# A change to a kernel

A Trainium2 kernel in raw Bass. Each change is traced through the code before it is run; then its result is given, and at the end why.

## The inputs

From the reference program:

~~~python
kernel_name = 'mk_seq_preln_d1_jaxref_r8_752ed8'
~~~

The reference program's inputs, by name, type and shape:

~~~text
L0_attn_x: float32 [8, 512, 128]
L0_attn_W_spec: float32 [128, 128]
L0_attn_W_decay: float32 [128, 64]
L0_attn_b_decay: float32 [64]
L0_attn_freqs: float32 [64]
L0_attn_W_out: float32 [128, 128]
L0_ffn_w_q: float32 [128, 2048]
L0_ffn_bn_gamma: float32 [2048]
L0_ffn_bn_beta: float32 [2048]
L0_ffn_keys: float32 [8, 32, 2, 128]
L0_ffn_down_embed: float32 [1024, 128]
L0_ffn_up_embed: float32 [1024, 128]
~~~

## The kernel

This version passes the check below. Parts that the changes do not touch are left out, as marked.

~~~python
from contextlib import ExitStack
import math
import concourse.bass as bass
from concourse import mybir
ALU = mybir.AluOpType
ACT = mybir.ActivationFunctionType
AX = mybir.AxisListType
F32 = mybir.dt.float32
F16 = mybir.dt.float16
U32 = mybir.dt.uint32
P = 128
D = 128
SEQ = 512
GROUPS = 8
TILES = SEQ // P
NTOK = GROUPS * SEQ
F = 64
H = 8
KD = 128
NK = 32
TOP = 8
HF = 2 * H
LO = 8
CH = TILES * H
COLS = SEQ // 2
EPS = 1e-5
ROUND = 1.5 * 2.0 ** 23
COARSE = 1.5 * 2.0 ** 10
WSCALE = 2.0 ** 14
# ... lines 30 to 32 left out
def wait(eng, sem, value):
    if isinstance(value, int) and value <= 0:
        return
    eng.wait_ge(sem, value)
class Chain:
    def __init__(self, eng, sem):
        self.eng, self.sem, self.n = eng, sem, 0
    def done(self, ins):
        ins.then_inc(self.sem, 1)
        self.n += 1
        return self.n
    def wait(self, n):
        self.eng.wait_ge(self.sem, n)
    def restart(self):
        if self.n:
            self.wait(self.n)
            self.eng.sem_clear(self.sem)
        self.n = 0
def touch(dve, sem, value, cell):
    wait(dve, sem, value)
# ... lines 53 to 63 left out
def active(s, lag):
    return not isinstance(s, int) or 0 <= s - lag < GROUPS
def build(nc, x, w_spec, w_decay, b_decay, freqs, w_out, w_q, bn_gamma, bn_beta, keys, down, up, out):
    with ExitStack() as whole:
        def sb(name, shape, dt=F32, ctx=whole):
            return ctx.enter_context(nc.sbuf_tensor(name, shape, dt))
        def sem(name):
            return whole.enter_context(nc.semaphore(name))
        banks = [whole.enter_context(nc.psum_tensor(f"bank{i}", [P, 512], F32)) for i in range(8)]
        x_sb = sb("x_sb", [P, NTOK])
        xn2T_all = sb("xn2T_all", [P, NTOK])
        ident = sb("ident", [P, P])
        ones = sb("ones", [P, P])
        eps_row = sb("eps_row", [P, TILES])
# ... lines 78 to 86 stand in the diff
                return sb(name, shape, dt, ctx)
            wq_sb = a("wq_sb", [P, HF * KD])
            keys_sb = a("keys_sb", [P, 2, 2, KD])
            down_sb = a("down_sb", [P, LO, D])
            gb_sb = a("gb_sb", [2 * HF, KD])
            wspec = a("wspec", [P, 2 * F])
            wswap = a("wswap", [P, 2 * F])
            wdec = a("wdec", [P, 2 * F])
            wout = a("wout", [P, D])
            woutsw = a("woutsw", [P, D])
            bdec = a("bdec", [P, 1])
            freq = a("freq", [P, 1])
            rates = a("rates", [P, 5])
            sgn = a("sgn", [P, 1])
            pos_t = a("pos_t", [P, SEQ])
            ph = a("ph", [P, 5, SEQ])
            cosT = a("cosT", [P, SEQ])
            sinT = a("sinT", [P, SEQ])
            st1 = a("st1", [P, 2, TILES, 6])
            mv1 = a("mv1", [P, 2, TILES, 2])
            rs1 = a("rs1", [P, 2, TILES])
            xn1 = a("xn1", [P, 2, SEQ])
            xn1T = a("xn1T", [P, 2, SEQ])
            decay = a("decay", [P, 2, SEQ])
            rot1 = a("rot1", [P, 2, SEQ])
            rot2 = a("rot2", [P, 2, SEQ])
            pin = a("pin", [P, 2, SEQ])
            state = a("state", [P, 2, SEQ])
            gcos = a("gcos", [P, 2, SEQ])
            gsin = a("gsin", [P, 2, SEQ])
            st2 = a("st2", [P, 2, TILES, 6])
            mv2 = a("mv2", [P, 2, TILES, 2])
            ve1 = a("ve1", [P, 2, TILES])
            ve2 = a("ve2", [P, 2, TILES])
            rs2 = a("rs2", [P, 2, TILES])
            xn2 = a("xn2", [P, 2, TILES, D + 1])
            zeros = a("zeros", [P, D + 1])
            wqT = a("wqT", [P, HF, P])
# ... lines 125 to 136 stand in the diff
            decay_done, rotated, pin_done, scanned = sem("decay_done"), sem("rotated"), sem("pin_done"), sem("scanned")
            rot_out, out_mm, x1_done = sem("rot_out"), sem("out_mm"), sem("x1_done")
            aggr2, rstd2, xn2_done = sem("aggr2"), sem("rstd2"), sem("xn2_done")
            xn2_psum, xn2T_done, gram_done = sem("xn2_psum"), sem("xn2T_done"), sem("gram_done")
            pool_chain, dve_chain = sem("pool_chain"), sem("dve_chain")
            late_mm, late_ev = sem("late_mm"), sem("late_ev")
            tp1, spec_u, spec_s, dec_p, out_p, tp2, gram_p, late_p = banks
            with nc.Block() as block:
# ... lines 145 to 157 stand in the diff
                    for dst, src in ((gb_sb[0:HF, :], bn_gamma.rearrange("(j k) -> j k", k=KD)),
                                     (gb_sb[HF:2 * HF, :], bn_beta.rearrange("(j k) -> j k", k=KD)),
                                     (keys_sb[:, :, :, :], keys.rearrange("(a h) k p d -> (h k) a p d", a=2)),
                                     (down_sb[:, :, :], down.rearrange("(c l) d -> c l d", l=LO)),
# ... lines 162 to 168 stand in the diff
                    pool.memset(eps_row[:, :], EPS)
                    pool.iota(pos_t[:, :], pattern=[[1, SEQ]], base=0, channel_multiplier=0,
                              allow_small_or_imprecise_dtypes=True).then_inc(tables, 1)
                    pool.memset(zeros[:, :], 0.0)
                    pool.memset(ones[:, :], 1.0)
                    pool.memset(xn2[:, :, :, D:D + 1], 1.0).then_inc(consts, 1)
# ... lines 175 to 180 stand in the diff
                            wait(pool, aggr1, g + 1)
                            chain.wait(chain.done(pool.tensor_tensor(ve1[:, q, :], mv1[:, q, :, 1], eps_row[:, :], ALU.add)))
                            pool.tensor_tensor(rs1[:, q, :], ve1[:, q, :], half_pow[:, 0:TILES], ALU.pow).then_inc(rstd1, 1)
                        if active(s, 1):
                            wait(pool, rotated, g1 + 1)
                            wait(pool, scanned, g1 - 1)
                            pool.tensor_tensor(pin[:, r, :], rot1[:, r, :], rot2[:, r, :], ALU.add).then_inc(pin_done, 1)
                        if active(s, 2):
                            wait(pool, aggr2, g2 + 1)
# ... lines 190 to 221 stand in the diff
                                    dst, src = wqT[:, 4 * n:4 * n + 4, :], late_p[:, :].rearrange("p (j d) -> p j d", d=P)
                                elif n < 6:
                                    dst = keysT[:, (n - 4) * H:(n - 3) * H, :]
                                    src = late_p[:, 0:H * NK].rearrange("p (h k) -> p h k", k=NK)
                                else:
                                    dst, src = downT[:, 4 * (n - 6):4 * (n - 5), :], late_p[:, :].rearrange("p (j d) -> p j d", d=P)
                                act.copy(dst, src).then_inc(late_ev, 1)
                            act.wait_ge(late_mm, 9)
                            act.copy(gbT[:, :], late_p[:, 0:2 * HF]).then_inc(late_ev, 1)
                    steps(act, 3, body)
                @block.vector
                def _(dve):
                    done = [0]
                    def then(ins):
                        ins.then_inc(table_step, 1)
                        done[0] += 1
# ... lines 238 to 261 stand in the diff
                            return x_sb[:, bass.ds(group * SEQ + c * P, P)]
                        if active(s, 0):
                            if isinstance(s, int):
                                dve.wait_ge(x_first, 16)
                            else:
# ... lines 267 to 285 stand in the diff
                                              x_sb[:, bass.ds(g2 * SEQ, SEQ)], ALU.add).then_inc(x1_done, 1)
                            touch(dve, x1_done, g2 + 1, idle[:, 2 * TILES + q:2 * TILES + q + 1])
                            for c in range(TILES):
                                ins = dve.bn_stats(st2[:, q, c, :], tile(g2, c))
                            chain.wait(chain.done(ins))
# ... lines 291 to 303 stand in the diff
                            wait(dve, rot_out, g1 - 1)
                            dve.tensor_tensor_scan(out=state[:, r, :], data0=decay[:, r, :], data1=pin[:, r, :],
                                                   initial=0.0, op0=ALU.mult, op1=ALU.add).then_inc(scanned, 1)
                        if active(s, 2):
                            wait(dve, rstd2, g2 + 1)
                            for c in range(TILES):
                                ins = dve.tensor_scalar(xn2[:, q, c, 0:D], tile(g2, c), mv2[:, q, c, 0:1],
                                                        rs2[:, q, c:c + 1], ALU.subtract, ALU.mult)
                            ins.then_inc(xn2_done, 1)
                        chain.restart()
                    chain = Chain(dve, dve_chain)
                    steps(dve, 3, body)
                @block.tensor
                def _(pe):
                    pe.wait_ge(consts, 2)
                    pe.matmul(gram_p[:, 0:P + 1], zeros[:, 0:P], zeros[:, :], start=True, stop=False)
                    def late_transposes():
                        pe.wait_ge(w_late, W_LATE)
                        for n in range(9):
                            if n:
                                pe.wait_ge(late_ev, n)
                            if n < 4:
                                for j in range(4):
                                    m = pe.transpose(late_p[:, j * P:(j + 1) * P], wq_sb[:, (4 * n + j) * KD:(4 * n + j + 1) * KD], ident[:, :])
                            elif n < 6:
                                for b in range(2):
                                    m = pe.transpose(late_p[:, b * P:(b + 1) * P], keys_sb[:, b, n - 4, :], ident[:, :])
                            elif n < 8:
                                for j in range(4):
                                    m = pe.transpose(late_p[:, j * P:(j + 1) * P], down_sb[:, 4 * (n - 6) + j, :], ident[:, :])
                            else:
                                m = pe.transpose(late_p[:, 0:2 * HF], gb_sb[:, :], ident[0:2 * HF, 0:2 * HF])
# ... lines 336 to 364 stand in the diff
                                pe.matmul(gram_p[:, 0:P + 1], xn2[:, q, c, 0:D], xn2[:, q, c, :], start=False, stop=False)
                            wait(pe, xn2T_done, g2)
# ... lines 367 to 377 stand in the diff
                    def then(ins):
                        ins.then_inc(fold, 1)
                        done[0] += 1
# ... lines 381 to 432 stand in the diff
            idx = a("idx", [P, 2, 2, CH, TOP])
            cand = a("cand", [P, CH, NP])
            ecand = a("ecand", [P, CH, NP])
            top = a("top", [P, CH, TOP])
            posu = a("posu", [P, 2, CH, TOP], U32)
            gap = a("gap", [P, 2, CH, TOP])
            ex = a("ex", [P, CH, TOP])
# ... lines 440 to 447 left out
            whi = a("whi", [P, COLS], F16)
            wlo = a("wlo", [P, COLS], F16)
            half_off = a("half_off", [P, 1])
            X = a("X", [P, P, COLS], F16)
            Yhi = a("Yhi", [P, 2 * LO, COLS], F16)
            Ylo = a("Ylo", [P, 2 * LO, COLS], F16)
            act_g = a("act_g", [P, LO, SEQ])
# ... lines 455 to 461 stand in the diff
            g_mm, g_ev, w_mm, w_ev, wg_done, up_mm = sem("g_mm"), sem("g_ev"), sem("w_mm"), sem("w_ev"), sem("wg_done"), sem("up_mm")
            axis_top, gap_done, exp_done, w_done = sem("axis_top"), sem("gap_done"), sem("exp_done"), sem("w_done")
            e_done, slots_mm = sem("e_done"), sem("slots_mm")
            built, fin = sem("built"), sem("fin")
            NB = 8
            TB = COLS // NB
            half_ready = sem("half_ready")
            with nc.Block() as block:
# ... lines 470 to 476 stand in the diff
                            wait(sp, fin, s - 2 + 1)
                            sp.dma_start(out[bass.ds(s - 2, 1)].rearrange("b (c p) d -> p (b c) d", p=P),
                                         ob[:, q, :].rearrange("p (c d) -> p c d", d=D)).then_inc(out_sent[q], 16)
                    steps(sp, 3, body)
                    for q in range(2):
# ... lines 482 to 488 stand in the diff
                            pe.wait_ge(xs_in[q], xs_count(s, q))
# ... lines 490 to 496 stand in the diff
                                pe.matmul(gp[l % 2][:, :], downT[:, l, :], xn2T_all[:, bass.ds(g2 * SEQ, SEQ)],
                                          start=True, stop=True).then_inc(g_mm, 1)
                            wait(pe, built, g2 + 1)
                            for b in range(NB):
                                wait(pe, w_ev, g2 * NB + max(b - 1, 0))
                                for t in range(b * TB, (b + 1) * TB):
                                    o = wp[b % 2][:, (t % TB) * 2 * LO:(t % TB + 1) * 2 * LO]
                                    pe.matmul(o, X[:, :, t], Yhi[:, :, t], start=True, stop=False)
                                    m = pe.matmul(o, X[:, :, t], Ylo[:, :, t], start=False, stop=True)
                                m.then_inc(w_mm, 1)
                            wait(pe, fin, g2)
                            for c in range(TILES):
                                wait(pe, wg_done, g2 * TILES + c + 1)
# ... lines 510 to 513 left out
                        if active(s, 1):
                            wait(pe, e_done, g1 + 1)
                            wait(pe, w_done, g1 + 1)
                            wait(pe, built, g1)
# ... lines 518 to 526 left out
                def _(act):
                    def body(s, q):
                        g, g2 = s, s - 2
                        if active(s, 0):
                            for c in range(TILES):
                                wait(act, sim_mm[c], g + 1)
                                wait(act, axis_top, g)
                                act.copy(sim[:, c, :, :], simp[c % 2][:, :].rearrange("p (j k) -> p j k", k=NK)).then_inc(sim_ev[c], 1)
                        if active(s, 2):
                            wait(act, wg_done, g2 * TILES)
                            for l in range(LO):
                                wait(act, g_mm, g2 * LO + l + 1)
                                act.activation(act_g[:, l, :], gp[l % 2][:, :], ACT.Gelu_apprx_tanh).then_inc(g_ev, 1)
                            wait(act, up_mm, g2)
                            for b in range(NB):
                                wait(act, w_mm, g2 * NB + b + 1)
                                t0 = (b * TB) % P
                                m2 = b * TB // P
                                dst = wsb[:, :, :].rearrange("p l (m r t) -> p m t r l", m=2, r=2)[:, m2, t0:t0 + TB, :, :]
                                act.copy(dst, wp[b % 2][:, :].rearrange("p (t r l) -> p t r l", r=2, l=LO)).then_inc(w_ev, 1)
                        if active(s, 0):
                            wait(act, gap_done, g + 1)
                            wait(act, w_done, g)
                            act.activation(ex[:, :, :], gap[:, q, :, :], ACT.Exp).then_inc(exp_done, 1)
                    steps(act, 3, body)
                @block.gpsimd
                def _(pool):
# ... lines 554 to 556 left out
                    def body(s, q):
                        g1, g2, r = s - 1, s - 2, 1 - q
                        if active(s, 1):
# ... lines 560 to 562 left out
                            for a0, a1, nb in AROWS:
# ... lines 564 to 567 left out
                                ins = pool.tensor_tensor(o, ia, ib, ALU.add)
# ... lines 569 to 571 left out
                            for c, (pa, pb) in enumerate(PAIRS):
# ... lines 573 to 576 left out
                                src = ecand[:, :, c:c + 1].to_broadcast([P, CH, n])
                                dst = eslot[:, :, :] if c == 0 else e
                                chain.wait(chain.done(pool.tensor_tensor(dst, e, src, ALU.mult)))
                                if c:
                                    ins = pool.tensor_tensor(eslot[:, :, k0:], eslot[:, :, k0:], e, ALU.add)
# ... lines 582 to 592 left out
                    chain = Chain(pool, pool_chain)
                    steps(pool, 3, body)
                @block.vector
                def _(dve):
                    dve.wait_ge(half_ready, 1)
                    chain = Chain(dve, dve_chain)
                    def body(s, q):
# ... lines 600 to 696 left out
~~~

## The check

Each version is built for the chip and then run in the instruction-level simulator with its race detector on. The run must end, and the outputs must be finite and agree with the reference within bounds. A version can fail by a data race, a semaphore race, a deadlock, NaN or inf, wrong values, a read of memory that it has not written, or a refusal by the build. The simulator fills memory that was never written with NaN and refuses most reads of bytes that still belong to an earlier tile. The race detector takes semaphore waits and drains, with what follows from them, as order. Queue order serves between TensorE's matmuls and transposes, except in the row-tile case below; on another engine it does not order a compute instruction's write after an earlier compute instruction's read, whatever the distance. It also counts as data races, when nothing orders them, two engines on one PSUM bank and 32-partition quadrant, reads included; two matmuls from different row tiles of one tiling mode into one bank and quadrant; and two Pool instructions in which different Q7 cores both read or both write the same 16 partitions, the cores being counted from each operand's start partition. A wait on an engine's compute instruction covers its earlier compute instructions. Most reads of SBUF or PSUM bytes last written under another tensor's name are refused, padding included.

## Change 1, to the kernel above

~~~diff
--- before.py
+++ after.py
@@ -78,9 +78,13 @@
         downT = sb("downT", [P, LO, P])
         up_sb = sb("up_sb", [P, LO, D])
         fold_M = sb("fold_M", [P, HF * NK])
-        fold_b = sb("fold_b", [1, HF * NK])
+        fold_b = sb("fold_b", [HF, HF * NK])
+        own_block = sb("own_block", [HF, HF * NK])
+        ident_w = sb("ident_w", [P, P])
+        xs = sb("xs", [P, 2, SEQ])
         idle = sb("idle", [1, 2 * (TILES + 1)])
         half_pow = sb("half_pow", [P, 16])
+        xs_in = [sem("xs_in0"), sem("xs_in1")]
         xr = x.rearrange("b (c p) d -> p (b c) d", p=P)
         with ExitStack() as ctx:
             def a(name, shape, dt=F32):
@@ -125,12 +129,12 @@
             keysT = a("keysT", [P, HF, NK])
             gbT = a("gbT", [P, 2 * HF])
             gram = a("gram", [P, P + 1])
-            prod = a("prod", [P, HF * KD])
-            stat = a("stat", [P, 6, HF])
+            prod = a("prod", [P, HF, P])
+            stat = a("stat", [P, 7, HF])
             normA = a("normA", [P, HF])
             normB = a("normB", [P, HF])
             keysA = a("keysA", [P, HF, NK])
-            x_first, x_rest, w_in, w_late = sem("x_first"), sem("x_rest"), sem("w_in"), sem("w_late")
+            x_first, x_rest, f_in, w_in, w_late = sem("x_first"), sem("x_rest"), sem("f_in"), sem("w_in"), sem("w_late")
             consts, tables, table_step, sines = sem("consts"), sem("tables"), sem("table_step"), sem("sines")
             aggr1, rstd1, xn1_done = sem("aggr1"), sem("rstd1"), sem("xn1_done")
             xn1_psum, xn1T_done, spec_mm, decay_mm = sem("xn1_psum"), sem("xn1T_done"), sem("spec_mm"), sem("decay_mm")
@@ -145,13 +149,8 @@
                 @block.sync
                 def _(sp):
                     sp.dma_start(x_sb[:, 0:2 * SEQ].rearrange("p (t d) -> p t d", d=D), xr[:, 0:2 * TILES, :]).then_inc(x_first, 16)
-                    for dst, src in ((freq[0:F, :], freqs.rearrange("(f a) -> f a", a=1)),
-                                     (freq[F:P, :], freqs.rearrange("(f a) -> f a", a=1)),
-                                     (bdec[0:F, :], b_decay.rearrange("(f a) -> f a", a=1)),
-                                     (bdec[F:P, :], b_decay.rearrange("(f a) -> f a", a=1)),
-                                     (wspec[:, :], w_spec), (wswap[:, 0:F], w_spec[:, F:2 * F]),
-                                     (wswap[:, F:2 * F], w_spec[:, 0:F]), (wdec[:, 0:F], w_decay),
-                                     (wdec[:, F:2 * F], w_decay), (wout[:, :], w_out),
+                    for dst, src in ((wspec[:, :], w_spec), (wswap[:, 0:F], w_spec[:, F:2 * F]),
+                                     (wswap[:, F:2 * F], w_spec[:, 0:F]), (wout[:, :], w_out),
                                      (woutsw[0:F, :], w_out[F:2 * F, :]), (woutsw[F:P, :], w_out[0:F, :])):
                         sp.dma_start(dst, src).then_inc(w_in, 16)
                     sp.dma_start(x_sb[:, 2 * SEQ:].rearrange("p (t d) -> p t d", d=D), xr[:, 2 * TILES:, :]).then_inc(x_rest, 16)
@@ -162,7 +161,8 @@
                                      (up_sb[:, :, :], up.rearrange("(c l) d -> c l d", l=LO)),
                                      (wq_sb[:, :], w_q)):
                         sp.dma_start(dst, src).then_inc(w_late, 16)
-                W_IN, W_LATE = 16 * 12, 16 * 6
+                TABLE_STEPS = 13
+                W_FREQ, W_IN, W_LATE = 16 * 2, 16 * 10, 16 * 6
                 @block.gpsimd
                 def _(pool):
                     pool.memset(half_pow[:, :], -0.5)
@@ -175,6 +175,11 @@
                     pool.wait_ge(consts, 1)
                     pool.affine_select(out=ident[:, :], in_=zeros[:, 0:P], compare_op=ALU.not_equal, fill=1.0,
                                        base=0, pattern=[[-1, P]], channel_multiplier=1).then_inc(consts, 1)
+                    pool.affine_select(out=ident_w[:, :], in_=zeros[:, 0:P], compare_op=ALU.not_equal, fill=WSCALE,
+                                       base=0, pattern=[[-1, P]], channel_multiplier=1)
+                    ob_ = own_block[:, :].rearrange("p (j k) -> p j k", k=NK)
+                    pool.affine_select(out=ob_, in_=ones[0:HF, 0:1].unsqueeze(2).to_broadcast([HF, HF, NK]), compare_op=ALU.is_equal,
+                                       fill=0.0, base=0, pattern=[[-1, HF], [0, NK]], channel_multiplier=1)
                     def body(s, q):
                         g, g1, g2, r = s, s - 1, s - 2, 1 - q
                         if active(s, 0):
@@ -190,32 +195,41 @@
                             chain.wait(chain.done(pool.tensor_tensor(ve2[:, q, :], mv2[:, q, :, 1], eps_row[:, :], ALU.add)))
                             pool.tensor_tensor(rs2[:, q, :], ve2[:, q, :], half_pow[:, 0:TILES], ALU.pow).then_inc(rstd2, 1)
                         if active(s, 1):
+                            if isinstance(s, int) and s == 1:
+                                pool.wait_ge(sines, 2)
                             wait(pool, scanned, g1 + 1)
                             wait(pool, out_mm, g1 - 1)
                             pool.tensor_tensor(gcos[:, r, :], state[:, r, :], cosT[:, :], ALU.mult)
                             pool.tensor_tensor(gsin[:, r, :], state[:, r, :], sinT[:, :], ALU.mult).then_inc(rot_out, 1)
                         chain.restart()
                     chain = Chain(pool, pool_chain)
-                    pool.wait_ge(sines, 2)
                     steps(pool, 3, body)
                 @block.scalar
                 def _(act):
-                    act.wait_ge(table_step, 16)
-                    act.activation(cosT[:, :], ph[:, 1, :], ACT.Sin, scale=6.2831850).then_inc(sines, 1)
-                    act.activation(sinT[:, :], ph[:, 2, :], ACT.Sin, scale=sgn[:, 0:1]).then_inc(sines, 1)
-                    def body(s, q):
-                        g, g2 = s, s - 2
+                    for dst, src, to in ((freq[0:F, :], freqs.rearrange("(f a) -> f a", a=1), f_in),
+                                         (freq[F:P, :], freqs.rearrange("(f a) -> f a", a=1), f_in),
+                                         (wdec[:, 0:F], w_decay, w_in), (wdec[:, F:2 * F], w_decay, w_in),
+                                         (bdec[0:F, :], b_decay.rearrange("(f a) -> f a", a=1), w_in),
+                                         (bdec[F:P, :], b_decay.rearrange("(f a) -> f a", a=1), w_in)):
+                        act.dma_start(dst, src).then_inc(to, 16)
+                    def body(s, q):
+                        g, g1, g2, r = s, s - 1, s - 2, 1 - q
+                        if isinstance(s, int) and s == 1:
+                            act.wait_ge(table_step, TABLE_STEPS)
+                            act.activation(cosT[:, :], ph[:, 1, :], ACT.Sin, scale=6.2831850).then_inc(sines, 1)
+                            act.activation(sinT[:, :], ph[:, 2, :], ACT.Sin, scale=sgn[:, 0:1]).then_inc(sines, 1)
+                            act.wait_ge(w_in, W_IN)
+                        if active(s, 1):
+                            wait(act, decay_mm, g1 + 1)
+                            wait(act, scanned, g1 - 1)
+                            act.activation(decay[:, r, :], dec_p[:, :], ACT.Sigmoid, bias=bdec[:, 0:1]).then_inc(decay_done, 1)
                         if active(s, 0):
                             wait(act, xn1_psum, g + 1)
                             act.copy(xn1T[:, q, :], tp1[:, :]).then_inc(xn1T_done, 1)
                         if active(s, 2):
                             wait(act, xn2_psum, g2 + 1)
                             act.copy(xn2T_all[:, bass.ds(g2 * SEQ, SEQ)], tp2[:, :]).then_inc(xn2T_done, 1)
-                        if active(s, 0):
-                            wait(act, decay_mm, g + 1)
-                            wait(act, scanned, g - 1)
-                            act.activation(decay[:, q, :], dec_p[:, :], ACT.Sigmoid, bias=bdec[:, 0:1]).then_inc(decay_done, 1)
-                        if isinstance(s, int) and s == 1:
+                        if isinstance(s, int) and s == GROUPS:
                             for n in range(8):
                                 act.wait_ge(late_mm, n + 1)
                                 if n < 4:
@@ -238,24 +252,24 @@
                         dve.wait_ge(table_step, done[0])
                     dve.memset(sgn[0:F, :], 6.2831850)
                     dve.memset(sgn[F:P, :], -6.2831850)
-                    dve.wait_ge(w_in, W_IN)
-                    dve.wait_ge(tables, 1)
-                    then(dve.tensor_scalar(rates[:, 0:1], freq[:, :], 0.1, None, ALU.mult))
-                    then(dve.tensor_scalar(rates[:, 1:2], rates[:, 0:1], 1.0 / (2.0 * math.pi), None, ALU.mult))
-                    then(dve.tensor_scalar(rates[:, 2:3], rates[:, 1:2], COARSE, None, ALU.add))
-                    then(dve.tensor_scalar(rates[:, 3:4], rates[:, 2:3], COARSE, None, ALU.subtract))
-                    then(dve.tensor_tensor(rates[:, 4:5], rates[:, 1:2], rates[:, 3:4], ALU.subtract))
-                    then(dve.tensor_scalar(ph[:, 0, :], pos_t[:, :], rates[:, 3:4], None, ALU.mult))
-                    then(dve.tensor_scalar(ph[:, 3, :], ph[:, 0, :], ROUND, None, ALU.add))
-                    then(dve.tensor_scalar(ph[:, 4, :], ph[:, 3, :], ROUND, None, ALU.subtract))
-                    then(dve.tensor_tensor(ph[:, 3, :], ph[:, 0, :], ph[:, 4, :], ALU.subtract))
-                    then(dve.scalar_tensor_tensor(out=ph[:, 0, :], in0=pos_t[:, :], scalar=rates[:, 4:5], in1=ph[:, 3, :],
-                                                  op0=ALU.mult, op1=ALU.add))
-                    for to, shift in ((2, 0.0), (1, 0.25)):
-                        then(dve.tensor_scalar(ph[:, 3, :], ph[:, 0, :], shift, ROUND, ALU.add, ALU.add))
-                        then(dve.tensor_scalar(ph[:, 4, :], ph[:, 3, :], ROUND, None, ALU.subtract))
-                        then(dve.scalar_tensor_tensor(out=ph[:, to, :], in0=ph[:, 0, :], scalar=shift, in1=ph[:, 4, :],
-                                                      op0=ALU.add, op1=ALU.subtract))
+                    def rotation_tables():
+                        dve.wait_ge(f_in, W_FREQ)
+                        dve.wait_ge(tables, 1)
+                        then(dve.tensor_scalar(rates[:, 0:1], freq[:, :], 0.1, None, ALU.mult))
+                        then(dve.tensor_scalar(rates[:, 1:2], rates[:, 0:1], 1.0 / (2.0 * math.pi), None, ALU.mult))
+                        then(dve.tensor_scalar(rates[:, 3:4], rates[:, 1:2], COARSE, COARSE, ALU.add, ALU.subtract))
+                        then(dve.tensor_tensor(rates[:, 4:5], rates[:, 1:2], rates[:, 3:4], ALU.subtract))
+                        then(dve.tensor_scalar(ph[:, 0, :], pos_t[:, :], rates[:, 3:4], None, ALU.mult))
+                        then(dve.tensor_scalar(ph[:, 4, :], ph[:, 0, :], ROUND, ROUND, ALU.add, ALU.subtract))
+                        then(dve.tensor_tensor(ph[:, 3, :], ph[:, 0, :], ph[:, 4, :], ALU.subtract))
+                        then(dve.scalar_tensor_tensor(out=ph[:, 0, :], in0=pos_t[:, :], scalar=rates[:, 4:5], in1=ph[:, 3, :],
+                                                      op0=ALU.mult, op1=ALU.add))
+                        then(dve.tensor_scalar(ph[:, 4, :], ph[:, 0, :], ROUND, ROUND, ALU.add, ALU.subtract))
+                        then(dve.tensor_tensor(ph[:, 2, :], ph[:, 0, :], ph[:, 4, :], ALU.subtract))
+                        then(dve.tensor_scalar(ph[:, 3, :], ph[:, 0, :], 0.25, None, ALU.add))
+                        then(dve.tensor_scalar(ph[:, 4, :], ph[:, 3, :], ROUND, ROUND, ALU.add, ALU.subtract))
+                        then(dve.tensor_tensor(ph[:, 1, :], ph[:, 3, :], ph[:, 4, :], ALU.subtract))
+                        assert done[0] == TABLE_STEPS
                     def body(s, q):
                         g, g1, g2, r = s, s - 1, s - 2, 1 - q
                         def tile(group, c):
@@ -267,19 +281,26 @@
                                 dve.wait_ge(x_rest, 16)
                             for c in range(TILES):
                                 ins = dve.bn_stats(st1[:, q, c, :], tile(g, c))
-                            stats1 = chain.done(ins)
-                        if active(s, 1):
-                            if isinstance(s, int) and s == 1:
-                                dve.wait_ge(sines, 2)
+                            chain.wait(chain.done(ins))
+                            for c in range(TILES):
+                                ins = dve.bn_aggr(mv1[:, q, c, :], st1[:, q, c, :])
+                            ins.then_inc(aggr1, 1)
+                        if isinstance(s, int) and s == 1:
+                            dve.wait_ge(sines, 2)
+                        if active(s, 1):
                             wait(dve, spec_mm, g1 + 1)
                             wait(dve, pin_done, g1 - 1)
                             dve.tensor_tensor(rot1[:, r, :], spec_u[:, :], cosT[:, :], ALU.mult)
                             dve.tensor_tensor(rot2[:, r, :], spec_s[:, :], sinT[:, :], ALU.mult).then_inc(rotated, 1)
                         if active(s, 0):
-                            chain.wait(stats1)
-                            for c in range(TILES):
-                                ins = dve.bn_aggr(mv1[:, q, c, :], st1[:, q, c, :])
-                            ins.then_inc(aggr1, 1)
+                            wait(dve, rstd1, g + 1)
+                            wait(dve, xn1_psum, g - 1)
+                            for c in range(TILES):
+                                ins = dve.tensor_scalar(xn1[:, q, c * P:(c + 1) * P], tile(g, c), mv1[:, q, c, 0:1],
+                                                        rs1[:, q, c:c + 1], ALU.subtract, ALU.mult)
+                            ins.then_inc(xn1_done, 1)
+                        if isinstance(s, int) and s == 0:
+                            rotation_tables()
                         if active(s, 2):
                             wait(dve, out_mm, g2 + 1)
                             dve.tensor_tensor(x_sb[:, bass.ds(g2 * SEQ, SEQ)], out_p[:, :],
@@ -291,13 +312,6 @@
                             for c in range(TILES):
                                 ins = dve.bn_aggr(mv2[:, q, c, :], st2[:, q, c, :])
                             ins.then_inc(aggr2, 1)
-                        if active(s, 0):
-                            wait(dve, rstd1, g + 1)
-                            wait(dve, xn1_psum, g - 1)
-                            for c in range(TILES):
-                                ins = dve.tensor_scalar(xn1[:, q, c * P:(c + 1) * P], tile(g, c), mv1[:, q, c, 0:1],
-                                                        rs1[:, q, c:c + 1], ALU.subtract, ALU.mult)
-                            ins.then_inc(xn1_done, 1)
                         if active(s, 1):
                             wait(dve, pin_done, g1 + 1)
                             wait(dve, decay_done, g1 + 1)
@@ -336,29 +350,28 @@
                             m.then_inc(late_mm, 1)
                     def body(s, q):
                         g, g1, g2, r = s, s - 1, s - 2, 1 - q
+                        if active(s, 1):
+                            if isinstance(s, int) and s == 1:
+                                pe.wait_ge(w_in, W_IN)
+                            wait(pe, xn1T_done, g1 + 1)
+                            wait(pe, rotated, g1)
+                            pe.matmul(spec_u[:, :], wspec[:, :], xn1T[:, r, :], start=True, stop=True)
+                            pe.matmul(spec_s[:, :], wswap[:, :], xn1T[:, r, :], start=True, stop=True).then_inc(spec_mm, 1)
+                            wait(pe, decay_done, g1)
+                            pe.matmul(dec_p[:, :], wdec[:, :], xn1T[:, r, :], start=True, stop=True).then_inc(decay_mm, 1)
+                        if active(s, 2):
+                            wait(pe, rot_out, g2 + 1)
+                            wait(pe, x1_done, g2)
+                            for c in range(TILES):
+                                pe.matmul(out_p[:, c * D:(c + 1) * D], gcos[:, q, c * P:(c + 1) * P], wout[:, :], start=True, stop=False)
+                                m = pe.matmul(out_p[:, c * D:(c + 1) * D], gsin[:, q, c * P:(c + 1) * P], woutsw[:, :], start=False, stop=True)
+                            m.then_inc(out_mm, 1)
                         if active(s, 0):
                             wait(pe, xn1_done, g + 1)
                             wait(pe, xn1T_done, g)
                             for c in range(TILES):
                                 m = pe.transpose(tp1[:, c * P:(c + 1) * P], xn1[:, q, c * P:(c + 1) * P], ident[:, :])
                             m.then_inc(xn1_psum, 1)
-                            if isinstance(s, int) and s == 0:
-                                pe.wait_ge(w_in, W_IN)
-                            wait(pe, xn1T_done, g + 1)
-                            wait(pe, decay_done, g)
-                            pe.matmul(dec_p[:, :], wdec[:, :], xn1T[:, q, :], start=True, stop=True).then_inc(decay_mm, 1)
-                            wait(pe, rotated, g)
-                            pe.matmul(spec_u[:, :], wspec[:, :], xn1T[:, q, :], start=True, stop=True)
-                            pe.matmul(spec_s[:, :], wswap[:, :], xn1T[:, q, :], start=True, stop=True).then_inc(spec_mm, 1)
-                        if isinstance(s, int) and s == 1:
-                            late_transposes()
-                        if active(s, 1):
-                            wait(pe, rot_out, g1 + 1)
-                            wait(pe, x1_done, g1)
-                            for c in range(TILES):
-                                pe.matmul(out_p[:, c * D:(c + 1) * D], gcos[:, r, c * P:(c + 1) * P], wout[:, :], start=True, stop=False)
-                                m = pe.matmul(out_p[:, c * D:(c + 1) * D], gsin[:, r, c * P:(c + 1) * P], woutsw[:, :], start=False, stop=True)
-                            m.then_inc(out_mm, 1)
                         if active(s, 2):
                             wait(pe, xn2_done, g2 + 1)
                             for c in range(TILES):
@@ -367,11 +380,21 @@
                             for c in range(TILES):
                                 m = pe.transpose(tp2[:, c * P:(c + 1) * P], xn2[:, q, c, 0:D], ident[:, :])
                             m.then_inc(xn2_psum, 1)
+                        if isinstance(s, int) and s == GROUPS:
+                            late_transposes()
                     steps(pe, 3, body)
                     pe.matmul(gram_p[:, 0:P + 1], zeros[:, 0:P], zeros[:, :], start=False, stop=True).then_inc(gram_done, 1)
+            fold_t, fold_rs, fold_m, fold_b1, fold_ev = (sem("fold_t"), sem("fold_rs"), sem("fold_m"), sem("fold_b1"),
+                                                         sem("fold_ev"))
             fold = sem("fold")
-            fold_t, fold_e, fold_m, fold_rs, fold_ev = sem("fold_t"), sem("fold_e"), sem("fold_m"), sem("fold_rs"), sem("fold_ev")
+            PER = 3
+            SETS = [(b, range(b * PER, min((b + 1) * PER, HF))) for b in range((HF + PER - 1) // PER)]
             with nc.Block() as block:
+                @block.sync
+                def _(sp):
+                    sp.wait_ge(xn2T_done, GROUPS)
+                    for q in range(2):
+                        sp.dma_start(xs[:, q, :], xn2T_all[:, q * SEQ:(q + 1) * SEQ]).then_inc(xs_in[q], 16)
                 @block.vector
                 def _(dve):
                     done = [0]
@@ -381,52 +404,51 @@
                         dve.wait_ge(fold, done[0])
                     dve.wait_ge(gram_done, 1)
                     then(dve.tensor_scalar(gram[:, :], gram_p[:, 0:P + 1], 1.0 / NTOK, None, ALU.mult))
-                    for n in range(4):
-                        dve.wait_ge(fold_t, n + 1)
-                        ins = dve.tensor_tensor(prod[:, n * 512:(n + 1) * 512], banks[n][:, :], wq_sb[:, n * 512:(n + 1) * 512], ALU.mult)
-                        ins.then_inc(fold, 1)
-                        done[0] += 1
-                    dve.wait_ge(fold_e, 1)
-                    sq, mean = banks[4][:, 0:HF], banks[4][:, HF:2 * HF]
-                    then(dve.tensor_copy(stat[:, 0, :], mean))
-                    then(dve.tensor_tensor(stat[:, 1, :], stat[:, 0, :], stat[:, 0, :], ALU.mult))
-                    then(dve.tensor_tensor(stat[:, 2, :], sq, stat[:, 1, :], ALU.subtract))
-                    then(dve.tensor_scalar(stat[:, 3, :], stat[:, 2, :], 0.0, EPS, ALU.max, ALU.add))
+                    for b, js in SETS:
+                        dve.wait_ge(fold_t, b + 1)
+                        t = banks[b][:, 0:len(js) * (P + 1)].rearrange("p (j d) -> p j d", d=P + 1)
+                        dve.tensor_tensor(prod[:, js[0]:js[-1] + 1, :], t[:, :, 0:P], wqT[:, js[0]:js[-1] + 1, :], ALU.mult)
+                        ins = dve.tensor_copy(stat[:, 0, js[0]:js[-1] + 1], t[:, :, P])
+                    then(ins)
+                    then(dve.tensor_reduce(stat[:, 1, :], prod[:, :, :], AX.X, ALU.add))
+                    then(dve.tensor_tensor(stat[:, 2, :], stat[:, 0, :], stat[:, 0, :], ALU.mult))
+                    then(dve.tensor_tensor(stat[:, 3, :], stat[:, 1, :], stat[:, 2, :], ALU.subtract))
+                    then(dve.tensor_scalar(stat[:, 4, :], stat[:, 3, :], 0.0, EPS, ALU.max, ALU.add))
                     dve.wait_ge(fold_rs, 1)
-                    then(dve.tensor_tensor(normA[:, :], stat[:, 4, :], gbT[:, 0:HF], ALU.mult))
-                    then(dve.tensor_tensor(stat[:, 5, :], stat[:, 0, :], normA[:, :], ALU.mult))
-                    dve.tensor_tensor(normB[:, :], gbT[:, HF:2 * HF], stat[:, 5, :], ALU.subtract).then_inc(fold, 1)
+                    then(dve.tensor_tensor(normA[:, :], stat[:, 5, :], gbT[:, 0:HF], ALU.mult))
                     dve.tensor_tensor(keysA[:, :, :], keysT[:, :, :], normA[:, :].unsqueeze(2).to_broadcast([P, HF, NK]),
                                       ALU.mult).then_inc(fold, 1)
+                    done[0] += 1
+                    then(dve.tensor_tensor(stat[:, 6, :], stat[:, 0, :], normA[:, :], ALU.mult))
+                    then(dve.tensor_tensor(normB[:, :], gbT[:, HF:2 * HF], stat[:, 6, :], ALU.subtract))
+                    assert done[0] == 10
+                    dve.wait_ge(fold_b1, 1)
+                    dve.tensor_tensor(fold_b[:, :], banks[6][0:HF, :], own_block[:, :], ALU.mult).then_inc(fold_ev, 1)
                 @block.gpsimd
                 def _(pool):
-                    pool.wait_ge(fold, 9)
-                    pool.tensor_tensor(stat[:, 4, :], stat[:, 3, :], half_pow[:, :], ALU.pow).then_inc(fold_rs, 1)
+                    pool.wait_ge(fold, 6)
+                    pool.tensor_tensor(stat[:, 5, :], stat[:, 4, :], half_pow[:, :], ALU.pow).then_inc(fold_rs, 1)
                 @block.tensor
                 def _(pe):
                     pe.wait_ge(fold, 1)
-                    for n in range(4):
-                        pe.matmul(banks[n][:, :], gram[:, 0:P], wq_sb[:, n * 512:(n + 1) * 512], start=True, stop=True).then_inc(fold_t, 1)
+                    for b, js in SETS:
+                        for k, j in enumerate(js):
+                            m = pe.matmul(banks[b][:, k * (P + 1):(k + 1) * (P + 1)], wq_sb[:, j * KD:(j + 1) * KD], gram[:, :],
+                                          start=True, stop=True)
+                        m.then_inc(fold_t, 1)
+                    pe.wait_ge(fold, 8)
                     for j in range(HF):
-                        pe.matmul(banks[4][:, HF + j:HF + j + 1], wq_sb[:, j * KD:(j + 1) * KD], gram[:, P:P + 1], start=True, stop=True)
-                    pe.wait_ge(fold, 5)
-                    for j in range(HF):
-                        m = pe.matmul(banks[4][:, j:j + 1], prod[:, j * KD:(j + 1) * KD], ones[:, 0:1], start=True, stop=True)
-                    m.then_inc(fold_e, 1)
-                    pe.wait_ge(fold, 13)
-                    for j in range(HF):
-                        pe.matmul(banks[5][:, j * NK:(j + 1) * NK], wqT[:, j, :], keysA[:, j, :], start=True, stop=True)
-                        m = pe.matmul(banks[6][0:1, j * NK:(j + 1) * NK], normB[:, j:j + 1], keysT[:, j, :], start=True, stop=True)
+                        m = pe.matmul(banks[5][:, j * NK:(j + 1) * NK], wqT[:, j, :], keysA[:, j, :], start=True, stop=True)
                     m.then_inc(fold_m, 1)
+                    pe.wait_ge(fold, 10)
+                    pe.matmul(banks[6][0:HF, :], normB[:, :], keysT[:, :, :].rearrange("p j k -> p (j k)"), start=True, stop=True).then_inc(fold_b1, 1)
                 @block.scalar
                 def _(act):
                     act.wait_ge(fold_m, 1)
-                    act.copy(fold_M[:, :], banks[5][:, :])
-                    act.copy(fold_b[:, :], banks[6][0:1, :]).then_inc(fold_ev, 1)
+                    act.copy(fold_M[:, :], banks[5][:, :]).then_inc(fold_ev, 1)
         with ExitStack() as ctx:
             def a(name, shape, dt=F32):
                 return sb(name, shape, dt, ctx)
-            xs = a("xs", [P, 2, SEQ])
             sim = a("sim", [P, TILES, HF, NK])
             best = a("best", [P, 2, CH, TOP])
             bidx = a("bidx", [P, 2, CH, TOP], U32)
@@ -455,7 +477,6 @@
             wsb = a("wsb", [P, LO, SEQ])
             ob = a("ob", [P, 2, SEQ])
             simp, gp, wp, slot_p, up_p = banks[0:2], banks[2:4], banks[4:6], banks[6], banks[7]
-            xs_in = [sem("xs_in0"), sem("xs_in1")]
             out_sent = [sem("out_sent0"), sem("out_sent1")]
             sim_mm = [sem(f"sim_mm{c}") for c in range(TILES)]
             sim_ev = [sem(f"sim_ev{c}") for c in range(TILES)]
@@ -470,7 +491,7 @@
                 @block.sync
                 def _(sp):
                     def body(s, q):
-                        if active(s, 0):
+                        if not isinstance(s, int) or 2 <= s < GROUPS:
                             wait(sp, sim_mm[TILES - 1], s - 1)
                             sp.dma_start(xs[:, q, :], xn2T_all[:, bass.ds(s * SEQ, SEQ)]).then_inc(xs_in[q], 16)
                         if active(s, 2):
@@ -482,7 +503,7 @@
                         sp.wait_ge(out_sent[q], 16 * GROUPS // 2)
                 @block.tensor
                 def _(pe):
-                    pe.wait_ge(fold_ev, 1)
+                    pe.wait_ge(fold_ev, 2)
                     def body(s, q):
                         g, g1, g2 = s, s - 1, s - 2
                         if active(s, 0):
@@ -490,7 +511,7 @@
                             for c in range(TILES):
                                 wait(pe, sim_ev[(c + 2) % TILES], g + 1 if c >= 2 else g)
                                 pe.matmul(simp[c % 2][:, :], xs[:, q, c * P:(c + 1) * P], fold_M[:, :], start=True, stop=False)
-                                pe.matmul(simp[c % 2][:, :], ones[0:1, :], fold_b[:, :], start=False, stop=True).then_inc(sim_mm[c], 1)
+                                pe.matmul(simp[c % 2][:, :], ones[0:HF, :], fold_b[:, :], start=False, stop=True).then_inc(sim_mm[c], 1)
                         if active(s, 2):
                             for l in range(LO):
                                 wait(pe, g_ev, g2 * LO + max(l - 1, 0))
~~~

### Trace

1. Hunks in order.
 - Allocation: `fold_b` becomes [16, 512]. `own_block`, `ident_w` and `xs` are added at outer scope, and `xs_in` moves up.
 - Phase 1 tensors: `prod` becomes [P, 16, 128], `stat` [P, 7, 16], and semaphore `f_in` is new.
 - DMAs: sp keeps 6 on `w_in`. act issues 2 on `f_in` and 4 on `w_in`.
 - Pool: two `affine_select`, and the `sines` wait moves to s == 1.
 - act: Sin moves to s == 1, decay moves to active(s,1), late copies move to s == 8.
 - dve: table chain of 13, statistics reordered.
 - pe: spectral and decay matmuls move to s−1, output matmuls to s−2, late transposes to s == 8.
 - Fold block rewritten on `banks[0..5]` and `banks[6]`. Phase 3: `xs` loads start at s = 2, `fold_ev` target is 2, bias matmul has K = 16.

2. Semaphore totals. sp on `w_in`: wspec, two wswap, wout, two woutsw = 6; act adds wdec twice and bdec twice = 4. That is 10·16 = 160 = `W_IN`. `f_in` gets 2·16 = 32 = `W_FREQ`. The late list is unchanged at 6. `rotation_tables` counts: rates 0, 1, 3, 4 (4 steps); ph0, ph4, ph3, ph0 (8); ph4, ph2 (10); ph3, ph4, ph1 (13). The assert holds. Each `then` waits for `table_step`, so each read follows its write. The `sgn` memsets precede these on dve, and act waits for 13, which covers them.

3. Numerics of the tables. Does fusing ROUND add and subtract lose the rounding? VectorE computes in fp32, one ALU stage per op, so the intermediate is fp32. `COARSE` fused works the same way. In ph2 = ph0 − round(ph0), ph1 = (ph0+0.25) − round, each argument lies in ±0.5, times 2π. The scale 6.2831850 keeps it inside π.

4. Sine order at s == 1. dve reaches `wait_ge(sines, 2)` at s = 1 after bn_aggr; the tables were issued at dve s = 0 before that. act at s = 1 waits for 13 and emits `sines`. Before that act did s = 0: `xn1_psum` ≥ 1, copy. Pool at s = 1 waits `sines` late. cosT is read by Pool after its wait. If `steps` peels early values as integers, s = 0, 1 are ints; the test `s == 1` already served the old code. `s == GROUPS` needs step 8 to be an int too. The body of `steps` is omitted; with 3 stages the tail (s = 8, 9) must be peeled, since `active` on an int checks the upper bound and a register step counts as active in all stages. At s = 8 stage 0 is inactive, so s = 8 cannot be a register step.

5. Deadlock walk, s = 0. dve: stats, aggr1 = 1, waits rstd1 1 (Pool s = 0), xn1, xn1_done 1, tables. pe: transposes, xn1_psum 1. act: xn1T_done 1.
 s = 1, pe: xn1T_done ≥ 1, rotated ≥ 0, spec_mm 1, decay_mm 1; then xn1_done ≥ 2, xn1T_done ≥ 1. act: Sin, decay after decay_mm 1, decay_done 1, then xn1_psum ≥ 2. dve: aggr1 2, rotated 1 after spec_mm 1, then rstd1 ≥ 2, xn1, xn1_done 2; then pin_done ≥ 1, decay_done ≥ 1, scan. Pool: rstd1 2, then rotated ≥ 1, pin_done 1, then scanned ≥ 1, rot_out 1. All satisfied.

6. Middle trip s = 2. pe: xn1T_done ≥ 2, rotated ≥ 1, decay_done ≥ 1; then rot_out ≥ 1, x1_done ≥ 0, out_mm 1; then xn1_done ≥ 3; then xn2_done ≥ 1. dve: aggr1 3, spec_mm ≥ 2, rotated 2, rstd1 ≥ 3, `xn1_psum` ≥ 1, xn1_done 3; out_mm ≥ 1, x1_done 1, stats, aggr2 1; scan; rstd2 ≥ 1, xn2_done 1. Pool: rstd1 3, pin, aggr2 ≥ 1, rstd2 1, scanned ≥ 2, out_mm ≥ 0, rot_out 2. act: decay, copy tp1 after xn1_psum 3, xn2_psum ≥ 1, copy. dve's scan needs pin_done 2, which Pool gives before it waits on aggr2. No cycle.

7. Reuse hazards. xn1T slot q is written by act at s after xn1_psum s+1. Its former readers are the spec and dec matmuls of group s−2 (pe step s−1), issued before the pe step-s transposes that raise xn1_psum to s+1; a wait on that increment covers them. tp1: pe waits xn1T_done ≥ g. dec_p: pe waits decay_done ≥ g1; spec_u: rotated ≥ g1.
 decay slot r is written for g1 after scanned ≥ g1−1, so scan g1−2 is done. gcos slot r for g1: Pool waits out_mm ≥ g1−1, covering group g1−2. state slot r: dve waits rot_out ≥ g1−1. rot1 slot r: dve waits pin_done ≥ g1−1. mv1 slot q at s: its readers are the xn1 ops of group s−2 on dve itself, and Pool's ve1.

8. Does dve overwriting mv1 (write after its own earlier read) have an order? `chain.wait(chain.done(bn_stats))` at step s waits on a later dve instruction than the xn1 op of s−2, and covers it. Writing st1 slot q at s follows bn_aggr reads of s−2; `touch` and chain waits in s−1 cover these. At s = 2, st1[0] was read by bn_aggr of s = 0; dve waited at s = 1 on its bn_stats completion, which covers it. Pool's read of mv1 of s−2: dve waited rstd1 ≥ s−1. xn1 slot q: xn1_psum ≥ g−1 covers group g−2.
 Pool's own rs1, ve1 writes: rs1 read by dve in s−2. Pool waits aggr1 ≥ s+1, raised after those dve reads.

9. Restart of chains: `chain.restart` waits for n, then clears. On dve the count per step is the stats1 entry, plus stats2 if active. Nothing else waits on `dve_chain`. At s = 9 (group 7, stage 2) dve uses only the second.

10. Late transposes at s = 8: pe runs them after tp2 work, w_late ≥ 96. pe waits late_ev ≥ n; act's 9 copies at s = 8 come after its xn2 copy. pe's waits at s = 9 include xn2_done 8, from dve. dve at s = 9 needs out_mm 8, which pe gives at s = 9 after the late transposes; act supplies late_ev independently. No cycle. `late_p` is its own bank 7, gram_p bank 6 accumulates throughout with start only once, and the late transposes do not touch it.

11. Pool `affine_select` for `ident_w`: zeros and consts are ready (`pool.wait_ge(consts, 1)` covers the memsets). For `own_block`, `in_` reads `ones[0:HF, 0:1]`, unsqueezed to [16,1,1] and broadcast to [16,16,32]; the ones memset precedes the increment waited on. The value p − j == 0 keeps 1, else 0: block diagonal. `ob_` is [16,16,32], pattern counts match. Engine partitions 0..15 belong to core 0. Nothing here reads another core's output. `ident_w` has no reader printed; harmless. `own_block` is read by dve in the fold block, after the Block end barrier and after many Pool increments.

12. Fold block. SETS: PER = 3, HF = 16 gives 6 sets, the last with one element. Each uses at most 3·129 = 387 columns ≤ 512 on banks 0..5. gram is at gram_p = banks[6], not overlapped. `start=True` three times in one bank clears bits only; each output is complete in one matmul, so nothing is lost. Output t[d', :] = wq_j.T @ gram: rows are k, columns d; times wqT[k, j, d] summed gives w·G·w, the mean square. Column 128 gives the mean. In [P, j, d] layouts wqT[:, 4n:4n+4, :] holds the transposed wq blocks: partition k, free d. Correct. gram is symmetric, so lhsT = wq_j (contract over d) and rhs = gram are right.

13. Counts on `fold`: gram 1; `ins` after the loop 2 (then); reduce 3; 4; 5; stat4 6. Pool waits 6. normA 7, keysA 8 (done incremented), stat6 9, normB 10. The assert holds. pe waits 1, 8, 10. The intermediate sets carry no increment, but `then(ins)` waits on the last copy, covering earlier ones. The last increment order is dve FIFO. keysA's wait: `then` for normA precedes it. PSUM: dve on bank b after fold_t b+1, while pe writes other banks. bank 5 is then reused by pe for fold_M after fold ≥ 8, later than dve's last read of it. banks[6]: dve's gram read completed before fold 1; pe writes it after fold 10.

14. fold_b1: banks[6][0:16] = normB.T @ keysT (moving [128, 512], contiguous): row j', column (j,k). Masked by `own_block`, only the diagonal block remains. The bias matmul with ones[0:16,:] sums the 16 rows, giving row j's value. K = 16 at partition 0 is legal. `fold_ev` gets 1 from dve and 1 from act, pe waits 2; both are needed, so one state meets it. act reads bank 5 while dve reads bank 6: different banks.

15. Does a fold_M bank conflict exist with pe's bias matmul? bank 5 is read by act after fold_m; pe next writes bank 6. Distinct.

16. `xs` prefetch. sp in the fold block loads groups 0 and 1 after xn2T_done ≥ 8, 16 on each `xs_in[q]`. Phase 3 issues s = 2..7, one per slot parity, wait sim_mm[3] ≥ s−1 (group s−2 done). The totals match one per group, so `xs_count(s, q)` stays valid. Its predicate `2 <= s < GROUPS` for an int equals the old one bar 0 and 1; register steps are all ≥ 2, since stage 2 is active there. Does the barrier at Block end matter for the DMA in flight? pe still waits `xs_in`.

17. Space. `xs` is 4 KiB moved from phase 3 to whole; phase 3 is net zero for it. Added in whole: own_block 2 KiB, ident_w 512 B; fold_b already reserved 2 KiB on all partitions. Phase 3 grows by 2.5 KiB. Its printed tensors: X = 128·256·2 = 65536; Yhi and Ylo = 16·256·2 = 8192 each; act_g 16384, wsb 16384, ob 4096, whi and wlo 512 each. Whole: x_sb 16384, xn2T_all 16384, ident and ones 1024, downT 4096, up_sb 4096, fold_M 2048, fold_b 2048, half_pow 64. idx 2·2·32·8·4 = 4096, best and bidx 2048 each, sim 4·16·32·4 = 8192; cand and ecand depend on NP, which is omitted. The sum of these is about 182 KB plus the 6.5 KiB of xs, own_block and ident_w, near 189 KB; with top, posu, gap, ex about 6 KB, 195 KB of about 212,800. The remaining lines are unseen, so the total cannot be formed. Phase 1 has ample room: prod stays 8 KiB.

18. Act DMAs write `freq`, `wdec`, `bdec`: readers wait. dve waits f_in 32 for freq; pe waits w_in 160 for wdec; act waits w_in 160 before the Sigmoid reading bdec. `w_in` from two queues is only awaited at the full total, so no intermediate ambiguity.

19. gcos `wout` reads at s = 2 follow pe's `w_in` wait at s = 1. Pool's new late wait on sines lets its rs1 work at s = 0 run earlier; its pin add still needs rotated, itself after sines. xn2's ones column and gram: unchanged. tp2: `wait(pe, xn2T_done, g2)`. xn2 slot q rewrite at s: the dve waits out_mm ≥ g2+1, which pe raises in step s after all step s−2 reads of xn2, so it covers them. out_p: pe waits x1_done ≥ g2.

20. Weighing. No fault follows from the printed lines. The riskiest new accesses are xn1T's rewrite with its spectral reads one step later, closed by `wait(act, xn1_psum, g + 1)`, and the phase 3 space growth, with part of the total unseen. The forecast is a pass, with residual doubt on space and on the broadcast `affine_select`.

Verdict before the run: it passes the check (chance of passing: 77 in 100).

### Result

The version passed the check.

## Why change 1 passed

A near version failed with a data race:

~~~text
PsumBankConflict: PSUM bank conflict (core 0): Activation READ(bank0) and the earlier DVE READ(bank0) both use PSUM bank 0, partitions 0-31, and nothing orders them: the earlier instruction is DVE instruction #249 and engine Activation is only synchronized with DVE instructions through #248.
Prior Instruction I-792 : DVE TensorTensor wait:S[fold_t]>=1 out=[dt.float32@prod_set:[[2048, 128], [1, 384]]] in=[dt.float32@bank0_set:[[512, 128], [129, 3], [1, 128]], dt.float32@wqT_set:[[2048, 128], [1, 384]]] op=AluOpType.mult 
Current Instruction I-869 : ACT TensorCopy wait:S[fold_t]>=1 out=[dt.float32@stat_set:[[112, 128], [1, 3]]] in=[dt.float32@bank0_set+128:[[512, 128], [129, 3]]] 
~~~

From that version to this one (the hunks that bear on the fault; 2 others are left out):

~~~diff
--- before.py
+++ after.py
@@ -407,10 +407,9 @@
                     for b, js in SETS:
                         dve.wait_ge(fold_t, b + 1)
-                        ins = dve.tensor_tensor(prod[:, js[0]:js[-1] + 1, :],
-                                                banks[b][:, 0:len(js) * (P + 1)].rearrange("p (j d) -> p j d", d=P + 1)[:, :, 0:P],
-                                                wqT[:, js[0]:js[-1] + 1, :], ALU.mult)
+                        t = banks[b][:, 0:len(js) * (P + 1)].rearrange("p (j d) -> p j d", d=P + 1)
+                        dve.tensor_tensor(prod[:, js[0]:js[-1] + 1, :], t[:, :, 0:P], wqT[:, js[0]:js[-1] + 1, :], ALU.mult)
+                        ins = dve.tensor_copy(stat[:, 0, js[0]:js[-1] + 1], t[:, :, P])
                     then(ins)
                     then(dve.tensor_reduce(stat[:, 1, :], prod[:, :, :], AX.X, ALU.add))
-                    dve.wait_ge(fold_mean, 1)
                     then(dve.tensor_tensor(stat[:, 2, :], stat[:, 0, :], stat[:, 0, :], ALU.mult))
                     then(dve.tensor_tensor(stat[:, 3, :], stat[:, 1, :], stat[:, 2, :], ALU.subtract))
@@ -447,9 +445,4 @@
                 @block.scalar
                 def _(act):
-                    for b, js in SETS:
-                        act.wait_ge(fold_t, b + 1)
-                        ins = act.copy(stat[:, 0, js[0]:js[-1] + 1],
-                                       banks[b][:, 0:len(js) * (P + 1)].rearrange("p (j d) -> p j d", d=P + 1)[:, :, P])
-                    ins.then_inc(fold_mean, 1)
                     act.wait_ge(fold_m, 1)
                     act.copy(fold_M[:, :], banks[5][:, :]).then_inc(fold_ev, 1)
~~~

The fragile spot is the evacuation of `banks[b]`. Each bank holds up to three 129-column blocks: 128 columns feed `prod`, and column `P` feeds `stat[:, 0, ...]`.

In the near version DVE took the products and ACT copied the means. Both were released by the same `fold_t`, which only orders each engine after the TensorE writes. The message names the pair on bank 0: the DVE TensorTensor and the ACT TensorCopy, with Activation synchronized with DVE only through #248 while the read is #249. Two reads of disjoint columns still conflict. The checker's stated rule and the Trainium skill's PSUM page both count two engines on one bank and 32-partition quadrant, reads included, and that page measured the collision on the chip.

Here both reads sit on DVE: `dve.tensor_tensor(prod[...], t[:, :, 0:P], ...)` then `ins = dve.tensor_copy(stat[:, 0, ...], t[:, :, P])`, so no second engine reads these banks during this drain. `then(ins)` waits for the last copy, which covers the earlier ones, before the reduce. ACT first reads `banks[5]` after `fold_m`, which TensorE raises only past `pe.wait_ge(fold, 8)`, and DVE's bank-5 reads precede that. While ACT copies `banks[5]`, DVE's masked read is of `banks[6]`.

The trace in hindsight. The forecast was right. Steps 13 to 15 decided it: DVE reads bank b after `fold_t` b+1, TensorE reuses bank 5 only after `fold` 8, and ACT's bank 5 differs from DVE's bank 6. They did not say that the product and mean reads of one bank share an engine, which is what the near version lacked.

The `fold` count to 10 and the 13 table steps recount correctly.

The pass settles the doubts on space and the broadcast `affine_select`. Step 4 rested on the omitted `steps`, step 16 on the omitted `xs_count`, and step 17 on a partial total.

To carry over. When one PSUM bank's result is drained in two parts that share a 32-partition quadrant, check that both reads are on one engine or that a wait orders them: a shared wait on the matmul does not, and disjoint columns or read-only access do not help.
